# Two sequence layers: token mixing, recurrence, retention, expert and gated MLPs

A Trainium2 kernel in raw Bass, and a series of changes to it. Each change is traced through the code, then its result is given.

The kernel runs its phases one after another, each in its own `nc.Block()`: setup, mixing with key and value, recurrence, an expert MLP, retention and two gated MLPs. The mixing phase makes four turns over four token tiles each: tensor multiplies into banks 4 to 7, vector takes moments and normalises, gpsimd computes reciprocal roots, and scalar applies affines and exponentials. `moments` issues `bn_stats` and `bn_aggr` for a list of tiles, with `memset`s of the tile `spare` between them. Within a block, engines are ordered only by semaphores: a `Signal` counts a fixed number of increments a turn, and `Steps` makes an engine wait for an instruction of its own. The Vector queue is strict FIFO, as the Trainium skill states in "PSUM — Partial Sum Buffer", so a wait on one vector instruction also covers those queued before it.

## The inputs

The reference program's inputs, by name, type and shape:

~~~text
L0_attn_x: float32 [2, 1024, 256]
L0_attn_W_key: float32 [64, 256]
L0_attn_W_value: float32 [64, 256]
L0_attn_W_output: float32 [256, 64]
L0_attn_W_shift: float32 [256, 256]
L0_attn_gate: float32 [256]
L0_attn_time_decay: float32 [64]
L0_attn_time_first: float32 [64]
L0_attn_ln_gamma: float32 [256]
L0_attn_ln_beta: float32 [256]
L0_ffn_router_w: float32 [256, 16]
L0_ffn_gate_w: float32 [16, 256, 96]
L0_ffn_up_w: float32 [16, 256, 96]
L0_ffn_down_w: float32 [16, 96, 256]
L0_c: float32 [2, 256]
L0_wmod: float32 [256, 1536]
L1_attn_attn_norm_w: float32 [256]
L1_attn_q_w: float32 [256, 256]
L1_attn_k_w: float32 [256, 256]
L1_attn_v_w: float32 [256, 512]
L1_attn_g_w: float32 [256, 512]
L1_attn_o_w: float32 [512, 256]
L1_attn_gnorm_w: float32 [64]
L1_attn_mlp_norm_w: float32 [256]
L1_attn_gate_w: float32 [256, 1408]
L1_attn_down_w: float32 [704, 256]
L1_ffn_wq_gate: int32 [704, 256]
L1_ffn_s_gate: float32 [704]
L1_ffn_wq_up: int32 [704, 256]
L1_ffn_s_up: float32 [704]
L1_ffn_wq_down: int32 [256, 704]
L1_ffn_s_down: float32 [256]
L1_c: float32 [2, 256]
L1_wmod: float32 [256, 1536]
~~~

## The kernel

This version passes the check below. Parts that the changes do not touch are left out, as marked.

~~~python
from contextlib import ExitStack
import numpy as np
import concourse.bass as bass
from concourse import mybir
F32 = mybir.dt.float32
F32R = mybir.dt.float32r
I32 = mybir.dt.int32
U32 = mybir.dt.uint32
ALU = mybir.AluOpType
ACT = mybir.ActivationFunctionType
AX = mybir.AxisListType
P = 128
B, T, D = 2, 1024, 256
J = T // P
KC = D // P
S = 64
E, FE = 16, 96
EG = 4
GW = E * FE // EG
H, DK, DV = 8, 32, 64
HV = H * DV
INTER = 704
IG = 2
IW = INTER // IG
MODS = 6
LN_EPS = 1e-5
RMS_EPS = 1e-6
MIN_GATE = 0.25
ZERO_POINT = 128.0
class Signal:
    def __init__(self, sem, per_turn, ahead=False):
        self.sem, self.per_turn, self.ahead = sem, per_turn, ahead
        self.base = per_turn if ahead else 0
    def now(self, turn, k=0):
        return turn * self.per_turn + (self.base + k + 1)
# ... lines 36 to 38 left out
    def pass_turns(self, turns):
        self.base += turns * self.per_turn
# ... lines 41 to 43 left out
class Steps:
    def __init__(self, eng, counts, turn=None):
        self.eng, self.counts, self.turn, self.k = eng, counts, turn, 0
    def __call__(self, instruction):
        instruction.then_inc(self.counts.sem, 1)
        self.eng.wait_ge(self.counts.sem, self.counts.now(0 if self.turn is None else self.turn, self.k))
        self.k += 1
    def end(self, turns=1):
        assert self.turn is None or self.k == self.counts.per_turn, (self.k, self.counts.per_turn)
        self.counts.base += turns * self.k
def f32(ap):
    return ap.bitcast(F32)
def product3(nc, out, terms, first=True, last=True):
    n = len(terms)
    for i, (lhs, rhs) in enumerate(terms):
        for k, (x, y) in enumerate(((0, 0), (0, 1), (1, 0))):
# ... lines 60 to 62 left out
class Memory(dict):
    def __init__(self, nc, stack, phase=""):
        self.nc, self.stack, self.phase = nc, stack, phase
    def add(self, name, shape, dt=F32):
        tile = self.stack.enter_context(self.nc.sbuf_tensor(self.phase + name, [P] + list(shape), dt))
        self[name] = tile
        return tile
    def pair(self, name, shape):
        both = [self.stack.enter_context(self.nc.sbuf_tensor(f"{self.phase}{name}_{x}", [P] + list(shape), F32R)) for x in ("hi", "lo")]
        self[name] = both
        return both
    def slots(self, names, shape, n, dt=F32):
        for name in names:
            self[name] = [self.stack.enter_context(self.nc.sbuf_tensor(f"{self.phase}{name}{s}", [P] + list(shape), dt))
                                   for s in range(n)]
    def pair_slots(self, names, shape, n):
        for name in names:
            self[name] = [[self.stack.enter_context(self.nc.sbuf_tensor(f"{self.phase}{name}{s}_{x}", [P] + list(shape), F32R))
                                    for x in ("hi", "lo")] for s in range(n)]
def flat(ap):
    return ap.rearrange("p a b -> p (a b)")
def row(tile, *index):
    *first, last = index
    ap = tile
    for i in first:
        ap = ap[:, i]
    return ap[:, bass.ds(last, 1), :].rearrange("p a d -> p (a d)")
MIX, DIAG = 0, KC * D
KV = DIAG + KC * P
OUT0 = KV + KC * P
ROUT = OUT0 + B * D
W0N = ROUT + KC * E
def build(nc, a, out):
    with ExitStack() as ctx:
        bank = [ctx.enter_context(nc.psum_tensor(f"bank{i}", [P, 512], F32)) for i in range(8)]
        def sem(name):
            return ctx.enter_context(nc.semaphore(name))
        keep = Memory(nc, ctx)
        keep.add("x", [B, J, D])
        keep.add("ident", [P])
        keep.add("neg_half", [H])
        keep.add("ln_eps", [1])
        keep.add("rms_eps", [1])
        keep.add("head_eps", [H])
        keep.add("norm_cols", [2, KC])
        keep.add("norm16", [2, KC])
        keep.add("gnorm_col", [1])
        keep.add("gnorm4", [1])
        keep.add("spare", [2 * B + 1])
        for l in range(2):
            keep.add(f"mod_col{l}", [MODS * KC, B])
            keep.add(f"gate_row{l}", [B, 2, D])
        keep.add("shift_scale", [B, 2, D])
        keep.pair("w_qkvg", [KC, 2 * D + 2 * HV])
        keep.pair("w_o", [HV // P, D])
        x_loaded = sem("x_loaded")
        with ExitStack() as early:
            lay0 = Memory(nc, early)
            lay0.pair("w0", [W0N])
            lay0.add("wkv_tok", [J, B, S])
            lay0.add("states", [T])
            lay0.add("decay", [1])
            lay0.add("ln_col", [2, KC])
            lay0.add("neg_u", [S])
            lay0.pair("w_gate", [KC, E * FE])
            lay0.pair("w_up", [KC, E * FE])
            lay0.pair("w_down", [E * FE // P, D])
            with ExitStack() as first:
                norm = FirstNorm(nc, sem, keep, Memory(nc, first, "first_"))
                with ExitStack() as tmp:
                    setup(nc, sem, a, bank, keep, lay0, Memory(nc, tmp, "setup_"), x_loaded, norm)
                with ExitStack() as tmp:
                    mix_and_key_value(nc, sem, a, bank, keep, lay0, Memory(nc, tmp, "mix_"), norm)
            recurrence(nc, sem, bank, keep, lay0)
            signals = {}
            with ExitStack() as tmp:
                gated_mlp(nc, sem, a, bank, keep, Memory(nc, tmp, "experts_"), "experts", lay0, None, signals)
        keep.pair("w_mlp", [KC, IG * 2 * IW])
        keep.pair("w_mlp_down", [IG * 3, D])
        keep.add("r2", [B, J, D])
        with ExitStack() as tmp:
            retention(nc, sem, a, bank, keep, Memory(nc, tmp, "ret_"))
        keep.pair("w_ffn", [KC, IG * 2 * IW])
        keep.pair("w_ffn_down", [IG * 3, D])
        with ExitStack() as tmp:
            gated_mlp(nc, sem, a, bank, keep, Memory(nc, tmp, "mlp_"), "mlp", None, None, signals)
        with ExitStack() as tmp:
            gated_mlp(nc, sem, a, bank, keep, Memory(nc, tmp, "ffn_"), "ffn", None, out, signals)
def moments(nc, v, step, spare, tiles, gone):
    for s, (stats, mv, x) in enumerate(tiles):
        nc.vector.memset(spare[:], 0.0)
        statistics = nc.vector.bn_stats(stats, x)
        if s:
            nc.vector.bn_aggr(tiles[s - 1][1], tiles[s - 1][0]).then_inc(gone.sem, 1)
        step(statistics)
    nc.vector.memset(spare[:], 0.0)
    nc.vector.bn_aggr(tiles[-1][1], tiles[-1][0]).then_inc(gone.sem, 1)
class FirstNorm:
    SLOTS = [(s, s // 2, s % 2) for s in range(2 * B)]
    def __init__(self, nc, sem, keep, m):
        n = len(self.SLOTS)
        self.nc, self.keep, self.m = nc, keep, m
        m.slots(["xn"], [D], n)
        m.slots(["stats"], [6], n)
        m.add("mv", [n, 2])
        m.add("ve", [n])
        m.add("rstd", [n])
        self.var, self.rstd, self.xn = Signal(sem("first_var"), n), Signal(sem("first_rstd"), 1), Signal(sem("first_xn"), n)
    def tile(self, t, b, h):
        return row(self.keep["x"], b, t + h * (J // 2))
    def moments(self, v, step, t):
        m, n = self.m, len(self.SLOTS)
        moments(self.nc, v, step, self.keep["spare"][:, n:n + 1], [(m["stats"][s][:], m["mv"][:, s, :], self.tile(t, b, h))
                                                       for s, b, h in self.SLOTS], self.var)
    def rsqrt(self, pool, step, t):
        m, n = self.m, len(self.SLOTS)
        pool.wait_ge(self.var.sem, self.var.now(t, n - 1))
        step(self.nc.gpsimd.tensor_tensor(m["ve"][:], m["mv"][:, :, 1:2].rearrange("p s a -> p (s a)"),
                                          self.keep["ln_eps"][:].to_broadcast([P, n]), ALU.add))
        self.nc.gpsimd.tensor_tensor(m["rstd"][:], m["ve"][:], self.keep["neg_half"][:, 0:n], ALU.pow).then_inc(self.rstd.sem, 1)
    def norm(self, v, t):
        m = self.m
        v.wait_ge(self.rstd.sem, self.rstd.now(t))
        for s, b, h in self.SLOTS:
            self.nc.vector.tensor_scalar(m["xn"][s][:], self.tile(t, b, h), m["mv"][:, s, 0:1], m["rstd"][:, s:s + 1],
                                         ALU.subtract, ALU.mult).then_inc(self.xn.sem, 1)
def setup(nc, sem, a, bank, keep, lay0, m, x_loaded, first):
    m.add("w_raw", [W0N])
    m.slots(["wmod"], [KC, MODS * D], 2)
    for name in ("c_col", "c_th", "c_sum", "c_silu"):
        m.add(name, [2, KC, B])
    m.slots(["rows"], [MODS, D], 2)
    m.add("pick", [B, P])
    for name in ("gate_bc", "gate_th", "mix_gain", "keep_gain"):
        m.add(name, [D])
    m.add("u_bc", [S])
    m.add("u_exp", [S])
    m.add("dec_raw", [1])
    m.add("sign", [2, D])
    N = 2 * D
    c_in, small, loaded, zeroed, c_tanh, gate_tanh, exps, silu, raw_ready, hi_ready, steps, pool_steps = (
        sem(n) for n in ("c_loaded", "small_loaded", "weights_loaded", "padding_zeroed", "c_tanh_done", "gate_tanh_done",
                         "exps_done", "silu_ready", "w0_raw_ready", "w0_hi_ready", "setup_steps", "setup_pool_steps"))
    wmod_in = [sem(f"wmod_loaded{l}") for l in range(2)]
    ident_in, rows_done, rows_copied, rows_ready, cols_done, wide_done = (sem(n) for n in (
        "ident_loaded", "rows_product", "rows_copied", "rows_ready", "columns_turned", "rows_repeated"))
    wide = [(flat(keep[f"gate_row{l}"][:, b]), l, b, 3 * l + b) for l in range(2) for b in range(B)]
    wide += [(flat(keep["shift_scale"][:, b]), 1, b, 2 + 3 * b) for b in range(B)]
    with nc.Block() as block:
        @block.sync
        def _(sp):
            sp.dma_start(m["c_col"][:], a["c"]).then_inc(c_in, 16)
            for l in range(2):
                sp.dma_start(m["wmod"][l][:], a["wmod"][l]).then_inc(wmod_in[l], 16)
            sp.dma_start(keep["x"][:], a["x"].rearrange("b (j p) d -> p b j d", p=P)).then_inc(x_loaded, 16)
        @block.gpsimd
        def _(pool):
            nc.gpsimd.memset(m["w_raw"][:, OUT0:ROUT], 0.0).then_inc(zeroed, 1)
            nc.gpsimd.memset(keep["neg_half"][:], -0.5).then_inc(zeroed, 1)
            nc.gpsimd.memset(keep["ln_eps"][:], LN_EPS).then_inc(zeroed, 1)
            nc.gpsimd.memset(keep["rms_eps"][:], RMS_EPS * D)
            nc.gpsimd.memset(keep["head_eps"][:], RMS_EPS * DV)
            pool.wait_ge(zeroed, 3)
            first.rsqrt(pool, Steps(pool, Signal(pool_steps, 0)), 0)
        @block.scalar
        def _(act):
            act.wait_ge(c_in, 16)
            nc.scalar.activation(m["c_th"][:], m["c_col"][:], ACT.Tanh, scale=0.5).then_inc(c_tanh, 1)
            act.dma_start(keep["ident"][:], a["ident"]).then_inc(ident_in, 16)
            act.dma_start(m["gate_bc"][:], a["gate"].partition_broadcast(P)).then_inc(small, 16)
            act.dma_start(m["u_bc"][:], a["time_first"].partition_broadcast(P)).then_inc(small, 16)
            act.dma_start(lay0["ln_col"][:], a["ln_cols"]).then_inc(small, 16)
            act.dma_start(keep["norm_cols"][:], a["norm_cols"]).then_inc(small, 16)
            act.dma_start(keep["gnorm_col"][:], a["gnorm_col"]).then_inc(small, 16)
            for b in range(B):
                act.dma_start(m["dec_raw"][S * b:S * b + S, :], a["time_decay"]).then_inc(small, 16)
            act.dma_start(m["w_raw"][:, MIX:DIAG], a["w_mix"]).then_inc(loaded, 16)
            act.dma_start(m["w_raw"][:, KV:OUT0], a["w_kv"]).then_inc(loaded, 16)
            act.dma_start(m["w_raw"][:, ROUT:W0N], a["router"]).then_inc(loaded, 16)
            act.wait_ge(zeroed, 2)
            for b in range(B):
                act.dma_start(m["w_raw"][S * b:S * b + S, OUT0 + b * D:OUT0 + (b + 1) * D], a["w_out0"]).then_inc(loaded, 16)
            act.wait_ge(small, 16 * 7)
            nc.scalar.activation(m["gate_th"][:], m["gate_bc"][:], ACT.Tanh, scale=0.5).then_inc(gate_tanh, 1)
            nc.scalar.activation(m["u_exp"][:], m["u_bc"][:], ACT.Exp).then_inc(exps, 1)
            nc.scalar.activation(lay0["decay"][:], m["dec_raw"][:], ACT.Exp).then_inc(exps, 1)
            def copy_rows(l):
                for n in range(3):
                    act.wait_ge(rows_done, 3 * l + n + 1)
                    nc.scalar.copy(flat(m["rows"][l][0:B, 2 * n:2 * n + 2, :]), bank[3 * l + n][0:B, :]).then_inc(rows_copied, 1)
            for l in range(2):
                copy_rows(l)
            act.wait_ge(raw_ready, 1)
            nc.scalar.copy(lay0["w0"][0][:], m["w_raw"][:]).then_inc(hi_ready, 1)
            for n, (target, _, _, i) in enumerate(wide):
                if n % 2 == 0:
                    act.wait_ge(wide_done, n + 1)
                    nc.scalar.copy(target, bank[i][:])
        @block.vector
        def _(v):
            step = Steps(v, Signal(steps, 0))
            v.wait_ge(c_tanh, 1)
            step(nc.vector.scalar_tensor_tensor(m["c_sum"][:], m["c_th"][:], 1.0, m["c_col"][:], ALU.add, ALU.mult))
            nc.vector.tensor_scalar(m["c_silu"][:], m["c_sum"][:], 0.5, None, ALU.mult).then_inc(silu, 1)
            v.wait_ge(ident_in, 16)
            for b in range(B):
                step(nc.vector.tensor_copy(m["pick"][0:B, b, :], keep["ident"][0:B, b:b + 1].to_broadcast([B, P])))
            v.wait_ge(gate_tanh, 1)
            step(nc.vector.tensor_scalar(m["mix_gain"][:], m["gate_th"][:], 0.5, 0.5, ALU.mult, ALU.add))
            step(nc.vector.tensor_scalar(m["keep_gain"][:], m["gate_th"][:], -0.5, 0.5, ALU.mult, ALU.add))
            v.wait_ge(exps, 1)
            nc.vector.tensor_scalar(lay0["neg_u"][:], m["u_exp"][:], -0.5, None, ALU.mult)
            nc.vector.tensor_scalar(keep["norm16"][:], keep["norm_cols"][:], float(D) ** 0.5, None, ALU.mult)
            nc.vector.tensor_scalar(keep["gnorm4"][:], keep["gnorm_col"][:], float(DV) ** 0.5 / 2, None, ALU.mult)
            def finish_rows(l):
                v.wait_ge(rows_copied, 3 * l + 3)
                rows = m["rows"][l][0:B].rearrange("p (h i) d -> p h i d", i=3)
                scale, gate = rows[:, :, 1, :], rows[:, :, 2, :]
                sign = m["sign"][0:B]
                step(nc.vector.tensor_scalar(scale, scale, 1.0, None, ALU.add))
                step(nc.vector.tensor_scalar(sign, gate, 0.0, 2.0, ALU.is_ge, ALU.mult))
                step(nc.vector.tensor_scalar(sign, sign, 1.0, None, ALU.subtract))
                step(nc.vector.tensor_tensor(gate, gate, sign, ALU.mult))
                nc.vector.scalar_tensor_tensor(gate, gate, MIN_GATE, sign, ALU.max, ALU.mult).then_inc(rows_ready, 1)
            finish_rows(0)
            v.wait_ge(loaded, 16 * 5)
            for k in range(KC):
                w = m["w_raw"][:, MIX + k * D:MIX + (k + 1) * D]
                step(nc.vector.tensor_tensor(w, w, m["mix_gain"][:], ALU.mult))
                step(nc.vector.tensor_tensor(m["w_raw"][:, DIAG + k * P:DIAG + (k + 1) * P], keep["ident"][:],
                                             m["keep_gain"][:, k * P:(k + 1) * P], ALU.mult))
            v.sem_inc(raw_ready, 1)
            finish_rows(1)
            v.wait_ge(x_loaded, 16)
            first.moments(v, step, 0)
            v.wait_ge(hi_ready, 1)
            nc.vector.tensor_tensor(lay0["w0"][1][:], m["w_raw"][:], f32(lay0["w0"][0][:]), ALU.subtract)
            for l in range(2):
                v.wait_ge(cols_done, l + 1)
                nc.vector.tensor_copy(keep[f"mod_col{l}"][:].rearrange("p m b -> p (m b)"), bank[6 + l][:, 0:MODS * KC * B])
            first.norm(v, 0)
            for n, (target, _, _, i) in enumerate(wide):
                if n % 2:
                    v.wait_ge(wide_done, n + 1)
                    nc.vector.tensor_copy(target, bank[i][:])
        @block.tensor
        def _(pe):
            pe.wait_ge(silu, 1)
            for l in range(2):
                pe.wait_ge(wmod_in[l], 16)
                for n in range(3):
                    for k in range(KC):
                        last = nc.tensor.matmul(bank[3 * l + n][0:B, :], m["c_silu"][:, l, k, :], m["wmod"][l][:, k, n * N:(n + 1) * N],
                                                start=(k == 0), stop=(k == KC - 1))
                    last.then_inc(rows_done, 1)
            for l in range(2):
                pe.wait_ge(rows_ready, l + 1)
                for i in range(MODS * KC):
                    last = nc.tensor.transpose(bank[6 + l][:, i * B:(i + 1) * B], flat(m["rows"][l][0:B])[:, i * P:(i + 1) * P],
                                               keep["ident"][0:B, 0:B])
                last.then_inc(cols_done, 1)
                for n, (_, layer, b, i) in enumerate(wide):
                    if layer != l:
                        continue
                    if n < 4:
                        for k, which in enumerate((2, 5)):
                            last = nc.tensor.matmul(bank[i][:, k * D:(k + 1) * D], m["pick"][0:B, b, :], m["rows"][l][0:B, which, :],
                                                    start=True, stop=True)
                    else:
                        last = nc.tensor.matmul(bank[i][:], m["pick"][0:B, b, :], flat(m["rows"][l][0:B, 0:2, :]), start=True, stop=True)
                    last.then_inc(wide_done, 1)
def mix_and_key_value(nc, sem, a, bank, keep, lay0, m, first):
    NS, TURNS = 2 * B, J // 2
    PIECE = KC * E * FE // TURNS
    slots = first.SLOTS
    m.slots(["mn"], [D], NS)
    m.slots(["feat", "mfeat"], [KC, P], NS)
    m.pair_slots(["f", "mf"], [KC, P], NS)
    m.slots(["mstats"], [6], NS)
    m.slots(["mmv"], [2], NS)
    m.slots(["mve", "mrstd"], [1], NS)
    m.slots(["kth", "karg", "kexp"], [S], NS)
    m.slots(["raw"], [PIECE], 3)
    experts = ((lay0["w_gate"], "w_gate"), (lay0["w_up"], "w_up"), (lay0["w_down"], "w_down"))
    def signal(name, per_turn=NS, ahead=False):
        return Signal(sem("mix_" + name), per_turn, ahead)
    xT, feat, f_hi, f_lo = (signal(n) for n in ("xT", "feat", "f_hi", "f_lo"))
    mixed, mvar, mrstd, mn, mT, mfeat, mf_hi, mf_lo = (signal(n) for n in (
        "mixed", "mvar", "mrstd", "mn", "mT", "mfeat", "mf_hi", "mf_lo"))
    kv, kth, karg, kexp = (signal(n) for n in ("kv", "ktanh", "karg", "kexp"))
    wkv = signal("wkv", ahead=True)
# ... lines 354 to 356 left out
    def piece(w, t):
        return flat(flat(w[:]).rearrange("p (t n) -> p t n", t=TURNS)[:, bass.ds(t, 1), :])
    with nc.Block() as block:
        @block.sync
        def _(sp):
            for sig in (wkv, raw_lo):
                sp.sem_inc(sig.sem, sig.per_turn)
            with nc.sync.Fori(0, TURNS) as t:
                for i, (_, name) in enumerate(experts):
                    sp.wait_ge(raw_lo.sem, raw_lo.before(t, i))
                    sp.dma_start(m["raw"][i][:], a[name][bass.ds(t, 1)].rearrange("a p n -> p (a n)")).then_inc(raw_in[i], 16)
        @block.gpsimd
        def _(pool):
            def low(t, full, pair, got, gone):
                for s, _, _ in slots:
                    pool.wait_ge(got.sem, got.now(t, s))
                    nc.gpsimd.tensor_tensor(pair[s][1][:], full[s][:], f32(pair[s][0][:]), ALU.subtract).then_inc(gone.sem, 1)
            def body(t, step, ahead=True):
                if ahead:
                    first.rsqrt(pool, step, t + 1)
                for s, _, _ in slots:
                    pool.wait_ge(mvar.sem, mvar.now(t, s))
                    step(nc.gpsimd.tensor_tensor(m["mve"][s][:], m["mmv"][s][:, 1:2], keep["ln_eps"][:], ALU.add))
                    nc.gpsimd.tensor_tensor(m["mrstd"][s][:], m["mve"][s][:], keep["neg_half"][:, 0:1], ALU.pow).then_inc(mrstd.sem, 1)
                low(t, m["mfeat"], m["mf"], mf_hi, mf_lo)
                if ahead:
                    low(t + 1, m["feat"], m["f"], f_hi, f_lo)
            low(0, m["feat"], m["f"], f_hi, f_lo)
            with nc.gpsimd.Fori(0, TURNS - 1) as t:
                step = Steps(pool, p_steps, t)
                body(t, step)
            step.end(TURNS - 1)
            step = Steps(pool, p_steps)
            body(TURNS - 1, step, False)
            step.end()
        @block.vector
        def _(v):
            def high(t, s, full, pair, got, gone):
                v.wait_ge(got.sem, got.now(t, s))
                nc.vector.tensor_copy(pair[s][0][:], full[s][:]).then_inc(gone.sem, 1)
            def weights_low(t, i):
                w, _ = experts[i]
                v.wait_ge(raw_hi.sem, raw_hi.now(t, i))
                nc.vector.tensor_tensor(piece(w[1], t), m["raw"][i][:], f32(piece(w[0], t)), ALU.subtract).then_inc(raw_lo.sem, 1)
            def body(t, step, ahead=True):
                if ahead:
                    first.moments(v, step, t + 1)
                def second_norm(s):
                    if s < 0:
                        return
                    v.wait_ge(mrstd.sem, mrstd.now(t, s))
                    nc.vector.tensor_scalar(m["mn"][s][:], bank[4 + s][:, 0:D], m["mmv"][s][:, 0:1], m["mrstd"][s][:],
                                            ALU.subtract, ALU.mult).then_inc(mn.sem, 1)
                for s, _, _ in slots:
                    v.wait_ge(mixed.sem, mixed.now(t, s))
                    moments(nc, v, step, keep["spare"][:, s:s + 1], [(m["mstats"][s][:], m["mmv"][s][:], bank[4 + s][:, 0:D])], mvar)
                    second_norm(s - 1)
                second_norm(NS - 1)
                if ahead:
                    first.norm(v, t + 1)
                for s, _, _ in slots:
                    high(t, s, m["mfeat"], m["mf"], mfeat, mf_hi)
                for s, _, _ in slots:
                    if s < len(experts):
                        weights_low(t, s)
                    if ahead:
                        high(t + 1, s, m["feat"], m["f"], feat, f_hi)
                for s, _, _ in slots:
                    v.wait_ge(kth.sem, kth.now(t, s))
                    nc.vector.scalar_tensor_tensor(m["karg"][s][:], m["kth"][s][:], 1.0, lay0["neg_u"][:], ALU.add,
                                                   ALU.mult).then_inc(karg.sem, 1)
                for s, b, h in slots:
                    v.wait_ge(kexp.sem, kexp.now(t, s))
                    o = lay0["wkv_tok"][:, bass.ds(t + h * TURNS, 1), b, :].rearrange("p a s -> p (a s)")
                    nc.vector.tensor_tensor(o, bank[4 + s][:, S:2 * S], m["kexp"][s][:], ALU.mult).then_inc(wkv.sem, 1)
            for s, _, _ in slots:
                high(0, s, m["feat"], m["f"], feat, f_hi)
            with nc.vector.Fori(0, TURNS - 1) as t:
                step = Steps(v, v_steps, t)
                body(t, step)
            step.end(TURNS - 1)
            step = Steps(v, v_steps)
            body(TURNS - 1, step, False)
            step.end()
        @block.scalar
        def _(act):
            def affine(t, bk, full, got, gone, columns):
                for s, b, _ in slots:
                    act.wait_ge(got.sem, got.now(t, s))
                    for c in range(KC):
                        scale, shift = columns(b, c)
                        last = nc.scalar.activation(full[s][:, c, :], bank[bk + s][:, c * P:(c + 1) * P], ACT.Identity, bias=shift, scale=scale)
                    last.then_inc(gone.sem, 1)
            def modulated(t):
                affine(t, 0, m["feat"], xT, feat, lambda b, c: (keep["mod_col0"][:, KC + c, b:b + 1], keep["mod_col0"][:, c, b:b + 1]))
            def body(t, ahead=True):
                for i, (w, _) in enumerate(experts):
                    act.wait_ge(raw_in[i], t * 16 + 16)
                    nc.scalar.copy(piece(w[0], t), m["raw"][i][:]).then_inc(raw_hi.sem, 1)
                affine(t, 4, m["mfeat"], mT, mfeat, lambda b, c: (lay0["ln_col"][:, 0, c:c + 1], lay0["ln_col"][:, 1, c:c + 1]))
                if ahead:
                    modulated(t + 1)
                for s, _, _ in slots:
                    act.wait_ge(kv.sem, kv.now(t, s))
                    nc.scalar.activation(m["kth"][s][:], bank[4 + s][:, 0:S], ACT.Tanh, scale=0.5).then_inc(kth.sem, 1)
                for s, _, _ in slots:
                    act.wait_ge(karg.sem, karg.now(t, s))
                    nc.scalar.activation(m["kexp"][s][:], m["karg"][s][:], ACT.Exp).then_inc(kexp.sem, 1)
            modulated(0)
            with nc.scalar.Fori(0, TURNS - 1) as t:
                body(t)
            body(TURNS - 1, False)
        @block.tensor
        def _(pe):
            def w0(first, n):
                return [w[:, first:first + n] for w in lay0["w0"]]
            def chunk(pair, c):
                return [x[:, c, :] for x in pair]
            def transposes(t, bk, src, got, gone):
                for s, _, _ in slots:
                    pe.wait_ge(got.sem, got.now(t, s))
                    for c in range(KC):
                        last = nc.tensor.transpose(bank[bk + s][:, c * P:(c + 1) * P], src[s][:, c * P:(c + 1) * P], keep["ident"][:])
                    last.then_inc(gone.sem, 1)
            def body(t, ahead=True):
                pe.wait_ge(f_lo.sem, f_lo.now(t, NS - 1))
                for s, b, h in slots:
                    partner = 2 * b + 1 - h
                    pe.wait_ge(wkv.sem, wkv.before(t, s))
                    product3(nc, bank[4 + s][:, 0:D], [(chunk(m["f"][partner], c), w0(MIX + c * D, D)) for c in range(KC)],
                             last=False)
                    for c in range(KC):
                        last = product3(nc, bank[4 + s][:, c * P:(c + 1) * P], [(chunk(m["f"][s], c), w0(DIAG + c * P, P))],
                                        first=False)
                    last.then_inc(mixed.sem, 1)
                transposes(t, 4, m["mn"], mn, mT)
                if ahead:
                    transposes(t + 1, 0, first.m["xn"], first.xn, xT)
                for s, _, _ in slots:
                    pe.wait_ge(mf_lo.sem, mf_lo.now(t, s))
                    product3(nc, bank[4 + s][:, 0:2 * S], [(chunk(m["mf"][s], c), w0(KV + c * P, P)) for c in range(KC)]
                             ).then_inc(kv.sem, 1)
            transposes(0, 0, first.m["xn"], first.xn, xT)
            with nc.tensor.Fori(0, TURNS - 1) as t:
                body(t)
            body(TURNS - 1, False)
def recurrence(nc, sem, bank, keep, lay0):
    turned, scanned = sem("wkv_turned"), sem("scanned")
    with nc.Block() as block:
        @block.tensor
        def _(pe):
            for j in range(J):
                nc.tensor.transpose(bank[j // 4][:, (j % 4) * P:(j % 4 + 1) * P],
                                    flat(lay0["wkv_tok"][:, j]), keep["ident"][:]).then_inc(turned, 1)
        @block.vector
        def _(v):
            half = T // 2
            for k in range(2):
                v.wait_ge(turned, (k + 1) * J // 2)
                if k:
                    v.wait_ge(scanned, 1)
                nc.vector.tensor_tensor_scan(lay0["states"][:, k * half:(k + 1) * half], lay0["decay"][:].to_broadcast([P, half]),
                                             bank[k][:], lay0["states"][:, half - 1:half] if k else 0.0,
                                             ALU.mult, ALU.add).then_inc(scanned, 1)
            v.wait_ge(scanned, 2)
class Cut:
    def __init__(self, nc, sem, m, a, name, parts):
        self.nc, self.a, self.parts = nc, a, parts
        n = len(parts)
        self.loaded = [sem(f"{name}_loaded{i}") for i in range(n)]
        self.scaled = Signal(sem(f"{name}_scaled"), n, True)
# ... lines 528 to 556 left out
def by_column(nc, columns):
    def scaling(out, raw, t):
        for k in range(out.shape[1]):
            last = nc.vector.tensor_scalar(out[:, k, :], raw[:, k, :], columns(k), None, ALU.mult)
        return last
    return scaling
def by_constant(nc, value):
    return lambda out, raw, t: nc.vector.tensor_scalar(out[:], raw[:], value, None, ALU.mult)
def from_codes(nc, scales):
    def scaling(out, raw, t):
# ... lines 567 to 570 left out
def gated_mlp(nc, sem, a, bank, keep, m, kind, lay0, out, signals):
    experts, mlp, ffn = kind == "experts", kind == "mlp", kind == "ffn"
    NS = B
    G, W = (EG, GW) if experts else (IG, IW)
    mod_col, gate_row = (keep["mod_col0"], keep["gate_row0"]) if experts else (keep["mod_col1"], keep["gate_row1"])
    which_gate = 0 if mlp else 1
    if experts:
        w_down = lay0["w_down"]
    else:
        w_in, w_down = (keep["w_mlp"], keep["w_mlp_down"]) if mlp else (keep["w_ffn"], keep["w_ffn_down"])
    m.slots(["xn", "tmp"], [D], NS)
    m.slots(["feat"], [KC, P], NS)
# ... lines 583 to 585 left out
    m.pair_slots(["h"], [3, P], NS)
    m.slots(["stats"], [6], NS)
    m.slots(["mv"], [2], NS)
    m.slots(["ve", "rstd"], [1], NS)
# ... lines 590 to 634 left out
    def A(s): return bank[4 * s]
    def GATE(s): return bank[4 * s + 1]
    def UP(s): return bank[4 * s + 2]
    def TURN(s): return bank[4 * s + 3]
    with nc.Block() as block:
        @block.sync
        def _(sp):
            if experts:
                for sig in (x_out, prod, attn):
                    sp.sem_inc(sig.sem, sig.per_turn)
                sp.dma_start(m["iota"][:], a["iota"].partition_broadcast(P)).then_inc(ready, 16)
            if mlp:
                sp.dma_start(m["s_in"][:], a["s_ffn"].partition_broadcast(P)).then_inc(ready, 16)
                sp.dma_start(m["s_down"][:], a["s_ffn_down"].partition_broadcast(P)).then_inc(ready, 16)
            if cut:
                cut.start(sp)
                with nc.sync.Fori(0, J) as t:
                    cut.load(sp, t)
            if out is not None:
                with nc.sync.Fori(0, J) as t:
                    for s in slots:
                        sp.wait_ge(x_out.sem, x_out.now(t, s))
                        sp.dma_start(out[s].rearrange("(j p) d -> j p d", p=P)[bass.ds(t, 1)].rearrange("a p d -> p (a d)"),
                                     row(keep["x"], s, t)).then_inc(stored, 16)
                sp.wait_ge(stored, 16 * NS * J)
        @block.gpsimd
        def _(pool):
            def states_low(t):
                if experts:
                    pool.wait_ge(st_hi.sem, st_hi.now(t))
                    nc.gpsimd.tensor_tensor(m["st"][1][:], lay0["states"][:, bass.ds(t * P, P)], f32(m["st"][0][:]),
                                            ALU.subtract).then_inc(st_lo.sem, 1)
            def rsqrt(t, step):
                for s in slots:
                    pool.wait_ge(moment.sem, moment.now(t, s))
                    if mlp:
                        step(nc.gpsimd.tensor_tensor(m["ve"][s][:], m["mv"][s][:, 0:1], keep["rms_eps"][:], ALU.add))
                    else:
                        step(nc.gpsimd.tensor_tensor(m["ve"][s][:], m["mv"][s][:, 1:2], keep["ln_eps"][:], ALU.add))
                    nc.gpsimd.tensor_tensor(m["rstd"][s][:], m["ve"][s][:], keep["neg_half"][:, 0:1], ALU.pow).then_inc(rstd.sem, 1)
            def lows(t):
                if not mlp:
                    for s in slots:
                        pool.wait_ge(f_hi.sem, f_hi.now(t, s))
                        nc.gpsimd.tensor_tensor(m["f"][s][1][:], m["feat"][s][:], f32(m["f"][s][0][:]), ALU.subtract).then_inc(f_lo.sem, 1)
            def weigh(t, gr):
                for s in slots:
                    if gr == 0:
                        pool.wait_ge(share.sem, share.now(t, s))
                    pool.wait_ge(prod.sem, prod.now(t, at(gr, s)))
                    nc.gpsimd.tensor_tensor(
                        m["hid"][s][:].rearrange("p (e f) -> p e f", f=FE), m["prod"][s][:].rearrange("p (e f) -> p e f", f=FE),
                        m["share"][s][:, gr * (E // G):(gr + 1) * (E // G)].unsqueeze(2).to_broadcast([P, E // G, FE]),
                        ALU.mult).then_inc(hid.sem, 1)
            def body(t, step, ahead=True):
                if ahead:
                    states_low(t + 1)
                for gr in range(1, G):
                    if experts:
                        weigh(t, gr)
                    if gr == 1 and ahead:
                        rsqrt(t + 1, step)
                if ahead:
                    lows(t + 1)
                    if experts:
                        weigh(t + 1, 0)
            step = Steps(pool, p_steps)
            states_low(0)
            rsqrt(0, step)
            step.end()
            lows(0)
            if experts:
                weigh(0, 0)
            with nc.gpsimd.Fori(0, J - 1) as t:
                step = Steps(pool, p_steps, t)
                body(t, step)
            step.end(J - 1)
            body(J - 1, None, False)
        @block.vector
        def _(v):
# ... lines 715 to 724 left out
            def norm(t):
                for s in slots:
                    v.wait_ge(rstd.sem, rstd.now(t, s))
                    if mlp:
                        nc.vector.tensor_scalar(m["xn"][s][:], row(keep["r2"], s, t), m["rstd"][s][:], None, ALU.mult).then_inc(xn.sem, 1)
                    else:
                        nc.vector.tensor_scalar(m["xn"][s][:], row(keep["x"], s, t), m["mv"][s][:, 0:1], m["rstd"][s][:],
                                                ALU.subtract, ALU.mult).then_inc(xn.sem, 1)
# ... lines 733 to 820 left out
        def _(act):
            def front(t):
# ... lines 823 to 825 left out
                if mlp:
                    for s in slots:
                        nc.scalar.activation(m["feat"][s][:].rearrange("p k n -> p (k n)"), row(keep["r2"], s, t), ACT.Square,
                                             accum_out=m["mv"][s][:, 0:1]).then_inc(moment.sem, 1)
            def features(t, s):
                act.wait_ge(xT.sem, xT.now(t, s))
# ... lines 832 to 951 left out
def retention(nc, sem, a, bank, keep, m):
    NS, HG = B, H // 4
    QK = 2 * H * DK
# ... lines 955 to 995 left out
    def bk(s, i): return bank[4 * s + i]
    with nc.Block() as block:
        @block.sync
        def _(sp):
            cut.start(sp)
            for sig in (S_lo, r2_out):
                sp.sem_inc(sig.sem, sig.per_turn)
            sp.dma_start(m["state_mask"][:], a["state_mask"]).then_inc(ready, 16)
            sp.dma_start(m["state_gain"][:], a["state_gain"]).then_inc(ready, 16)
            sp.dma_start(m["rope"][:], a["rope"][0]).then_inc(rope_in, 16)
            with nc.sync.Fori(0, J - 1) as t:
                cut.load(sp, t)
                sp.wait_ge(terms.sem, terms.now(t, NS - 1))
                sp.dma_start(m["rope"][:], a["rope"][bass.ds(t + 1, 1)].rearrange("a p c n -> p (a c) n")).then_inc(rope_in, 16)
            cut.load(sp, J - 1)
        @block.gpsimd
        def _(pool):
            for s in slots:
                for x in (*m["S"][s], m["state"][s]):
                    nc.gpsimd.memset(x[:] if x is m["state"][s] else f32(x[:]), 0.0).then_inc(zeroed, 1)
            def rsqrt(t, s, step, got, out, tmp, x, eps, gone):
                pool.wait_ge(got.sem, got.now(t, s))
                step(nc.gpsimd.tensor_tensor(tmp[s][:], x, eps[:], ALU.add))
                nc.gpsimd.tensor_tensor(out[s][:], tmp[s][:], keep["neg_half"][:, 0:out[s].shape[1]], ALU.pow).then_inc(gone.sem, 1)
            def layer_norm(t, step):
                for s in slots:
# ... lines 1022 to 1070 left out
        def _(v):
# ... lines 1072 to 1080 left out
            def normed(t):
                for s in slots:
                    v.wait_ge(hrstd.sem, hrstd.now(t, s))
                    nc.vector.tensor_scalar(m["hn"][s][:], row(keep["r2"], s, t), m["hrstd"][s][:], None, ALU.mult).then_inc(hn.sem, 1)
            def low(t, s, pair, ps, got, gone):
                v.wait_ge(got.sem, got.now(t, s))
                nc.vector.tensor_tensor(pair[1], ps, f32(pair[0]), ALU.subtract).then_inc(gone.sem, 1)
            def features_low(t, s):
                low(t, s, flats(m["f"][s]), bk(s, 2)[:, 0:D], f_hi, f_lo)
# ... lines 1090 to 1190 left out
        def _(act):
            def front(t):
                for s in slots:
                    act.wait_ge(h_ready.sem, h_ready.now(t, s))
                    nc.scalar.activation(m["hn"][s][:], row(keep["r2"], s, t), ACT.Square, accum_out=m["sumsq"][s][:]).then_inc(sumsq.sem, 1)
            def high(t, s, hi, src, got, gone):
                act.wait_ge(got.sem, got.now(t, s))
                nc.scalar.copy(hi, src).then_inc(gone.sem, 1)
            def features_high(t, s):
                high(t, s, flat(m["f"][s][0][:]), bk(s, 2)[:, 0:D], hT, f_hi)
# ... lines 1201 to 1258 left out
        def _(pe):
            def transposes(t, s, ps, src, n, got, gone):
                pe.wait_ge(got.sem, got.now(t, s))
                for c in range(n):
                    last = nc.tensor.transpose(ps[:, c * P:(c + 1) * P], src[s][:, c * P:(c + 1) * P], keep["ident"][:])
                last.then_inc(gone.sem, 1)
            def features(t, s):
                transposes(t, s, bk(s, 2), m["hn"], KC, hn, hT)
# ... lines 1267 to 1349 left out
def flats(pair):
    return [flat(x if isinstance(x, bass.AP) else x[:]) for x in pair]
def score_view(work):
    return work[:].rearrange("p a n -> p (a n)").rearrange("p (g h i) -> p g h i", g=H // 4, h=4)
def by_head(bank):
    return bank[:, 0:2 * P].rearrange("p (g i) -> p g i", i=P)
def kernel(**inputs):
# ... lines 1357 to 1393 left out
    a["gnorm_col"] = np.tile(g["L1_attn_gnorm_w"], 2).reshape(P, 1)
# ... lines 1395 to 1404 left out
    aps = {k: nc.dram_tensor("in_" + k, v.shape, mybir.dt.from_np(v.dtype), kind="ExternalInput").ap() for k, v in a.items()}
    out = nc.dram_tensor("out_0", (B, T, D), F32, kind="ExternalOutput").ap()
# ... lines 1407 to 1433 left out
~~~

## The check

Each version is built for the chip and then run in the instruction-level simulator with its race detector on. The run must end, and the outputs must be finite and agree with the reference within bounds. A version can fail by a data race (a PSUM bank conflict among them), a semaphore race, a deadlock, NaN or inf, wrong values, a read of memory that it has not written, or a refusal by the build. The simulator fills memory that was never written with NaN and refuses most reads of bytes that still belong to an earlier tile.

## Change 1, to the kernel above

This one passes the check and is taken as given; a later change starts from it.

~~~diff
--- before.py
+++ after.py
@@ -148,9 +148,14 @@
             gated_mlp(nc, sem, a, bank, keep, Memory(nc, tmp, "mlp_"), "mlp", None, None, signals)
         with ExitStack() as tmp:
             gated_mlp(nc, sem, a, bank, keep, Memory(nc, tmp, "ffn_"), "ffn", None, out, signals)
-def moments(nc, v, step, spare, tiles, gone):
+def moments(nc, v, step, spare, tiles, gone, arrive=None, between=None):
     for s, (stats, mv, x) in enumerate(tiles):
-        nc.vector.memset(spare[:], 0.0)
+        if between:
+            between(s)
+        if arrive:
+            arrive(s)
+        else:
+            nc.vector.memset(spare[:], 0.0)
         statistics = nc.vector.bn_stats(stats, x)
         if s:
             nc.vector.bn_aggr(tiles[s - 1][1], tiles[s - 1][0]).then_inc(gone.sem, 1)
~~~

## Change 2, to the kernel above

~~~diff
--- before.py
+++ after.py
@@ -108,7 +108,7 @@
         keep.add("norm16", [2, KC])
         keep.add("gnorm_col", [1])
         keep.add("gnorm4", [1])
-        keep.add("spare", [2 * B + 1])
+        keep.add("spare", [1])
         for l in range(2):
             keep.add(f"mod_col{l}", [MODS * KC, B])
             keep.add(f"gate_row{l}", [B, 2, D])
@@ -171,8 +171,8 @@
     def tile(self, t, b, h):
         return row(self.keep["x"], b, t + h * (J // 2))
     def moments(self, v, step, t):
-        m, n = self.m, len(self.SLOTS)
-        moments(self.nc, v, step, self.keep["spare"][:, n:n + 1], [(m["stats"][s][:], m["mv"][:, s, :], self.tile(t, b, h))
+        m = self.m
+        moments(self.nc, v, step, self.keep["spare"], [(m["stats"][s][:], m["mv"][:, s, :], self.tile(t, b, h))
                                                        for s, b, h in self.SLOTS], self.var)
     def rsqrt(self, pool, step, t):
         m, n = self.m, len(self.SLOTS)
@@ -409,7 +409,7 @@
                                             ALU.subtract, ALU.mult).then_inc(mn.sem, 1)
                 for s, _, _ in slots:
                     v.wait_ge(mixed.sem, mixed.now(t, s))
-                    moments(nc, v, step, keep["spare"][:, s:s + 1], [(m["mstats"][s][:], m["mmv"][s][:], bank[4 + s][:, 0:D])], mvar)
+                    moments(nc, v, step, keep["spare"], [(m["mstats"][s][:], m["mmv"][s][:], bank[4 + s][:, 0:D])], mvar)
                     second_norm(s - 1)
                 second_norm(NS - 1)
                 if ahead:
~~~

The change shrinks `spare` to one column, which `FirstNorm.moments` and the four per-slot `moments` calls of the mixing body now all clear. Two things are to be checked: whether a wait orders the closing `memset` of one `moments` call before the opening `memset` of the next, and whether every use of `keep["spare"]` stays inside a single column.

Each `moments` call closes with `nc.vector.memset(spare[:], 0.0)` and a `bn_aggr` that raises `gone`. In `FirstNorm.moments` the last wait is `step(statistics)` on slot 3's `bn_stats`, which is queued before that closing `memset`. The body then issues `v.wait_ge(mixed.sem, mixed.now(t, s))` and slot 0's opening `memset`.

`mixed` comes from tensor work gated by `f_lo` of turn t, which needs no vector work later than the copies that raise `f_hi` for turn t, and by `wkv`, which vector raises at the end of a body. Neither count follows the closing `memset`. `var` does, but vector meets its consequence no earlier than the `mrstd` wait of `second_norm(0)`, which gpsimd answers after its own wait on `var` and which stands after slot 1's `moments`. So two writes of the one column stand with no wait between them that covers the first. Slot 0's closing and slot 1's opening `memset` have the same gap, since `second_norm(-1)` returns at once, but they come later in the body.

The second place holds: both calls in the diff pass a tile whose `spare[:]` is one column. Both writes store 0.0, so a chip would not be harmed; the race detector's rule is broken.

Verdict: it fails with a data race.

Result: the version failed with a data race.

~~~text
RaceCondition: Single-core race (core 0)
WRITE(spare) without proper synchronization with prior op WRITE(spare) which is DVE instruction #62, but this WRITE is only synchronized with DVE instructions through #60.
Prior Instruction I-473 : DVE Memset wait:S[mix_v_steps]>=R[DVE_tmp_470] out=[dt.float32@spare_set:[[1, 128], [1, 1]]] mode=Const constant=0 
Current Instruction I-480 : DVE Memset wait:S[mix_mixed]>=R[DVE_tmp_477] out=[dt.float32@spare_set:[[1, 128], [1, 1]]] mode=Const constant=0 
~~~

## Change 3, on top of change 1

This one passes the check and is taken as given; a later change starts from it.

~~~diff
--- before.py
+++ after.py
@@ -176,8 +176,8 @@
     def tile(self, t, b, h):
         return row(self.keep["x"], b, t + h * (J // 2))
     def moments(self, v, step, t):
-        m, n = self.m, len(self.SLOTS)
-        moments(self.nc, v, step, self.keep["spare"][:, n:n + 1], [(m["stats"][s][:], m["mv"][:, s, :], self.tile(t, b, h))
+        m = self.m
+        moments(self.nc, v, step, self.keep["spare"], [(m["stats"][s][:], m["mv"][:, s, :], self.tile(t, b, h))
                                                        for s, b, h in self.SLOTS], self.var)
     def rsqrt(self, pool, step, t):
         m, n = self.m, len(self.SLOTS)
@@ -412,11 +412,10 @@
                     v.wait_ge(mrstd.sem, mrstd.now(t, s))
                     nc.vector.tensor_scalar(m["mn"][s][:], bank[4 + s][:, 0:D], m["mmv"][s][:, 0:1], m["mrstd"][s][:],
                                             ALU.subtract, ALU.mult).then_inc(mn.sem, 1)
-                for s, _, _ in slots:
-                    v.wait_ge(mixed.sem, mixed.now(t, s))
-                    moments(nc, v, step, keep["spare"][:, s:s + 1], [(m["mstats"][s][:], m["mmv"][s][:], bank[4 + s][:, 0:D])], mvar)
-                    second_norm(s - 1)
-                second_norm(NS - 1)
+                moments(nc, v, step, keep["spare"], [(m["mstats"][s][:], m["mmv"][s][:], bank[4 + s][:, 0:D]) for s, b, h in slots],
+                        mvar, lambda s: v.wait_ge(mixed.sem, mixed.now(t, s)), lambda s: second_norm(s - 2) if s > 1 else None)
+                for s in range(NS - 2, NS):
+                    second_norm(s)
                 if ahead:
                     first.norm(v, t + 1)
                 for s, _, _ in slots:
~~~

## Change 4, on top of change 3

~~~diff
--- before.py
+++ after.py
@@ -108,7 +108,7 @@
         keep.add("norm16", [2, KC])
         keep.add("gnorm_col", [1])
         keep.add("gnorm4", [1])
-        keep.add("spare", [2 * B + 1])
+        keep.add("spare", [1])
         for l in range(2):
             keep.add(f"mod_col{l}", [MODS * KC, B])
             keep.add(f"gate_row{l}", [B, 2, D])
@@ -407,8 +407,6 @@
                 if ahead:
                     first.moments(v, step, t + 1)
                 def second_norm(s):
-                    if s < 0:
-                        return
                     v.wait_ge(mrstd.sem, mrstd.now(t, s))
                     nc.vector.tensor_scalar(m["mn"][s][:], bank[4 + s][:, 0:D], m["mmv"][s][:, 0:1], m["mrstd"][s][:],
                                             ALU.subtract, ALU.mult).then_inc(mn.sem, 1)
~~~

The change shrinks `spare` to one column and removes the early return for negative `s` from `second_norm`. Two things are to be checked: whether every remaining use of `keep["spare"]` fits one column with its successive `memset`s ordered by waits, and whether `second_norm` is only ever called with slot numbers from 0 to `NS - 1`.

`FirstNorm.moments` and the mixing body both pass `keep["spare"]`, and `moments` writes it as `spare[:]`, which is column 0 of a `[P, 1]` tile. In `FirstNorm.moments` a `step` wait on a `bn_stats` follows each of the four pass clears. In setup the closing clear precedes the `bn_aggr` that completes `var`, on which the `rstd` wait of `first.norm(v, 0)` rests. In a mixing turn it is followed by the mixing call, whose passes run `arrive` instead of a clear and await four `bn_stats` queued behind it. Only then does the mixing call's one `memset` run. The `bn_aggr` after that `memset` raises `mvar`, gpsimd raises `mrstd`, and `second_norm(3)` waits for it ahead of the next turn's first clear. Every pair of writes is ordered.

The `between` callback is `lambda s: second_norm(s - 2) if s > 1 else None`, called with s from 0 to 3. It does nothing for 0 and 1 and names slots 0 and 1 for passes 2 and 3. The loop `for s in range(NS - 2, NS)` names slots 2 and 3. All four arguments lie in 0 to 3, so the deleted test was never true, and `mn` still rises four times.

Verdict: it passes the check.

Result: the version passed the check.

## Change 5, to the kernel above

~~~diff
--- before.py
+++ after.py
@@ -212,6 +212,7 @@
         @block.sync
         def _(sp):
             sp.dma_start(m["c_col"][:], a["c"]).then_inc(c_in, 16)
+            sp.dma_start(keep["ident"][:], a["ident"]).then_inc(ident_in, 16)
             for l in range(2):
                 sp.dma_start(m["wmod"][l][:], a["wmod"][l]).then_inc(wmod_in[l], 16)
             sp.dma_start(keep["x"][:], a["x"].rearrange("b (j p) d -> p b j d", p=P)).then_inc(x_loaded, 16)
@@ -228,7 +229,6 @@
         def _(act):
             act.wait_ge(c_in, 16)
             nc.scalar.activation(m["c_th"][:], m["c_col"][:], ACT.Tanh, scale=0.5).then_inc(c_tanh, 1)
-            act.dma_start(keep["ident"][:], a["ident"]).then_inc(ident_in, 16)
             act.dma_start(m["gate_bc"][:], a["gate"].partition_broadcast(P)).then_inc(small, 16)
             act.dma_start(m["u_bc"][:], a["time_first"].partition_broadcast(P)).then_inc(small, 16)
             act.dma_start(lay0["ln_col"][:], a["ln_cols"]).then_inc(small, 16)
~~~

The change moves the load of `keep["ident"]` from the scalar engine's queue to the sync engine's, after the `c_col` load and before the `wmod` loads. Two things are to be checked: whether every read of `ident`, by vector and by tensor, is ordered after `ident_in` reaches 16, and whether the scalar block relied on issuing that load itself for any later wait or count.

In `setup` vector executes `v.wait_ge(ident_in, 16)` before the `pick` copies, its first reads of `ident`; the diagonal products with `keep["ident"][:]` stand later in the same program. Tensor's first read is the transposes with `keep["ident"][0:B, 0:B]`, after `pe.wait_ge(rows_ready, l + 1)`. Vector raises `rows_ready` in `finish_rows`, beyond its `ident_in` wait, so tensor inherits the order. Its later transposes follow in its own program. One transfer feeds `ident_in`, and the Trainium skill's "DMA: Bandwidth & Descriptors" says that the full 16 means all data landed, whichever queue issued it.

The scalar block waits on `c_in`, `zeroed`, `small`, `rows_done`, `raw_ready` and `wide_done`, never on `ident_in`. `small` still gets 5 + B = 7 transfers for `16 * 7`, and `loaded` still gets 3 + B = 5 for vector's `16 * 5`. The sync block waits for nothing before the moved load, so it cannot be held up by a consumer of `ident`. Its neighbours fill `c_col`, `wmod` and `x`, each with its own semaphore, so no count is shared.

Verdict: it passes the check.

Result: the version passed the check.
